# A change to a kernel

A Trainium2 kernel in raw Bass. Each change is traced through the code before it is run; then its result is given, and at the end why.

## The inputs

From the reference program:

~~~python
kernel_name = 'mk_conv_seq_d2_conv_nhwc256_r4_d6868b'
~~~

The reference program's inputs, by name, type and shape:

~~~text
x: float32 [1, 64, 64, 64]
L0_conv_sin_i: float32 [1, 64, 16]
L0_conv_cos_i: float32 [1, 64, 16]
L0_conv_sin_j: float32 [1, 64, 16]
L0_conv_cos_j: float32 [1, 64, 16]
L0_conv_gia: float32 [64]
L0_conv_bia: float32 [64]
L0_conv_gib: float32 [64]
L0_conv_bib: float32 [64]
L0_conv_Wq_i: float32 [64, 64]
L0_conv_Wkv_i: float32 [64, 128]
L0_conv_Wo_i: float32 [64, 64]
L0_conv_bo_i: float32 [64]
L0_conv_gja: float32 [64]
L0_conv_bja: float32 [64]
L0_conv_gjb: float32 [64]
L0_conv_bjb: float32 [64]
L0_conv_Wq_j: float32 [64, 64]
L0_conv_Wkv_j: float32 [64, 128]
L0_conv_Wo_j: float32 [64, 64]
L0_conv_bo_j: float32 [64]
L1_conv_ln1_w: float32 [64]
L1_conv_ln1_b: float32 [64]
L1_conv_in_proj_w: float32 [328, 64]
L1_conv_conv_w: float32 [192, 4]
L1_conv_conv_b: float32 [192]
L1_conv_dt_bias: float32 [8]
L1_conv_A_log: float32 [8]
L1_conv_D_param: float32 [8]
L1_conv_ssm_norm_w: float32 [128]
L1_conv_out_proj_w: float32 [64, 128]
L1_conv_ff_g: float32 [64]
L1_conv_ff_v: float32 [64, 64]
L1_conv_ff_b: float32 [64]
L1_conv_ln2_w: float32 [64]
L1_conv_ln2_b: float32 [64]
L1_conv_fc1_g: float32 [64]
L1_conv_fc1_v: float32 [64, 64]
L1_conv_fc1_b: float32 [64]
L1_conv_fc2_g: float32 [64]
L1_conv_fc2_v: float32 [64, 64]
L1_conv_fc2_b: float32 [64]
~~~

## The kernel

This version passes the check below. Parts that the changes do not touch are left out, as marked.

~~~python
from contextlib import ExitStack
import numpy as np
import concourse.bass as bass
from concourse import mybir
F32 = mybir.dt.float32
ALU = mybir.AluOpType
ACT = mybir.ActivationFunctionType
AX = mybir.AxisListType.X
P = 128
GRID = 64
DIM = 64
HEADS, HD = 4, 16
SSM_H, SSM_P, STATE = 8, 16, 32
INNER = SSM_H * SSM_P
LN_EPS = 1e-5
TILES = GRID // 2
CT = 8
CHUNKS = TILES // CT
CW = CT * GRID
ATT_CHUNKS = 2 * CHUNKS
UNITS = 2 * ATT_CHUNKS
# ... lines 22 to 28 stand in the diff
COLS = dict(ga_j=1, ba_j=1, gb_j=1, bb_j=1, ga_i=1, ba_i=1, gb_i=1, bb_i=1, bo_j=1, bo_i=1, ln1_w=1,
            ln1_b=1, ln2_w=1, ln2_b=1, ff_g=1, ff_b=1, fc1_g=1, fc1_b=1, fc2_g=1, fc2_b=1, conv_bbc=1)
def offsets(widths):
    at, out = 0, {}
    for name, w in widths.items():
# ... lines 34 to 57 stand in the diff
        c += [("ut", q) for q in range(CHUNKS) if UT_STEP[q] == n]
        c += [("xt", q) for q in range(CHUNKS) if XT_STEP[q] == n]
        c += [("xp", k) for k, at in enumerate(XP_STEP) if at == n]
        steps[n] = (a, b, c)
    return steps
GROUPS = ((0, 8), (8, 16), (16, 24), (24, 28), (28, 32))
# ... lines 64 to 68 left out
SSM_STEPS = 41
# ... lines 70 to 73 left out
def ssm_uses():
    before = [("bc", 0), ("z0", 0), ("z1", 0)]
    steps = {m: [] for m in range(SSM_STEPS)}
# ... lines 77 to 85 left out
    for o in range(len(GROUPS)):
        for kind, at in zip(("f1", "f2", "fo"), MLP_STEPS[o]):
            steps[at].append((kind, o))
        steps[NORM_STEP[o]].append(("ht", o))
    return before, steps
def ring_plan(order, tail_at, scan_at):
# ... lines 92 to 102 stand in the diff
            turn = banks[0] + 1
        side.append(banks[0] if banks else 0)
        before.append([u for u in dict.fromkeys(held[b] for b in banks) if u])
# ... lines 106 to 108 left out
def build(nc, x, consts, params, cols, out):
# ... lines 110 to 126 left out
    with ExitStack() as ctx:
        def sb(name, shape, where=ctx):
            return where.enter_context(nc.sbuf_tensor(name, shape, F32))
        def sem(name):
            return ctx.enter_context(nc.semaphore(name))
        ring = ctx.enter_context(nc.psum_tensor("ring", [P, 3 * CW], F32))
        score = ctx.enter_context(nc.psum_tensor("score", [P, 2 * CW], F32))
        p_turn = ctx.enter_context(nc.psum_tensor("p_turn", [P, 2 * CW], F32))
        oz = ctx.enter_context(nc.psum_tensor("oz", [P, CW], F32))
        RING = [ring[:, CW * b:CW * b + CW] for b in range(3)]
        SCORE, PT = ([t[:, CW * b:CW * b + CW] for b in range(2)] for t in (score, p_turn))
        OUT, OUT_Z = oz[:, 0:CW // 2], oz[:, CW // 2:CW]
        DEC, YT = (SCORE[0], SCORE[1], oz[:, :]), PT
        GB = (RING[2][:, 0:4 * GRID], RING[2][:, 4 * GRID:8 * GRID])
# ... lines 141 to 146 left out
        def cst(name):
            return c_sb[:, co[name][0]:co[name][1]]
        def par(name):
            return p_sb[:, po[name][0]:po[name][1]]
        def col(name, a=0, b=P):
            return l_sb[a:b, lo[name][0]:lo[name][1]]
        eps_col = sb("eps_col", [P, 3])
        x_tok = sb("x_tok", [P, 16, 2 * DIM])
        back = sb("back", [P, 16, 2 * DIM])
        cen = sb("cen", [P, 2, CW])
        sqr = sb("sqr", [P, 2, CW])
        xhat = sb("xhat", [P, 2, CW])
        ln_s = sb("ln_s", [P, 2 * CHUNKS + len(GROUPS), CT])
        ln_n = sb("ln_n", [P, 2 * CHUNKS + len(GROUPS), CT])
        ln_v = sb("ln_v", [P, 2 * CHUNKS + len(GROUPS), CT])
        ln_l = sb("ln_l", [P, 2 * CHUNKS + len(GROUPS), CT])
# ... lines 163 to 170 stand in the diff
        w_bcb = sb("w_bcb", [P, 2 * STATE])
        w_ops = sb("w_ops", [P, 2 * P])
        w_ofd = sb("w_ofd", [P, 2, 2, DIM])
        nrm_q = sb("nrm_q", [P, 3, DIM])
# ... lines 175 to 182 left out
        att = ExitStack()
        xn_j = sb("xn_j", [P, TILES // 2, 2, GRID], att)
        xn_i = sb("xn_i", [P, GRID, TILES], att)
        q_rot = sb("q_rot", [P, 2, CW], att)
        k_bd = sb("k_bd", [P, 2, 2, CW], att)
        v_bd = sb("v_bd", [P, 2, CT * HEADS, 2 * HD], att)
# ... lines 189 to 193 left out
        z_inv = sb("z_inv", [P, 2, CW // 2], att)
        o_t = sb("o_t", [P, 2, CW], att)
        wo_b = sb("wo_b", [P, CW], att)
        wo_e = sb("wo_e", [P, CW], att)
        rot_cos = sb("rot_cos", [P, 2, CW], att)
# ... lines 199 to 205 stand in the diff
        ut_a = sb("ut_a", [P, TILES, 2, GRID], ssm)
        b_c = sb("b_c", [P, 2, CW], ssm)
        b_s = sb("b_s", [2 * STATE, 2, CW], ssm)
        c_s = sb("c_s", [2 * STATE, 2, CW], ssm)
        z_s = sb("z_s", [P, 2, 2, CT, GRID], ssm)
# ... lines 211 to 232 left out
        cols_in = sem("cols_in")
# ... lines 234 to 236 left out
        v_zeroed = sem("v_zeroed")
        sin_signed = sem("sin_signed")
        late_in = sem("late_in")
        mid_in = sem("mid_in")
        w_scaled = sem("w_scaled")
        bias_made = sem("bias_made")
        bias_here = sem("bias_here")
# ... lines 244 to 255 left out
        xn_ready = sem("xn_ready")
# ... lines 257 to 266 left out
        rotated = sem("rotated")
        k_swapped = sem("k_swapped")
        q_swapped = sem("q_swapped")
# ... lines 270 to 276 stand in the diff
        s_centred = sem("s_centred")
# ... lines 278 to 284 left out
        wo_biased = sem("wo_biased")
        wo_exped = sem("wo_exped")
        y_ready = sem("y_ready")
        y_turned = sem("y_turned")
# ... lines 289 to 330 left out
        xa_in = [sem(f"xa_in{q}") for q in range(CHUNKS)]
# ... lines 332 to 335 left out
        def filled(eng, use):
            r = ring_at[use]
            eng.wait_ge(ring_filled, r + 1)
            return bank_of(r)
# ... lines 340 to 347 stand in the diff
                "ht": (h_ready, g + 1), "f1": (f1_ready, g + 1), "f2": (f2_ready, g + 1),
                "fo": (o_added, g + 1), "fold": (w_out_ready, 1)}[kind]
            eng.wait_ge(signal, count)
# ... lines 351 to 366 left out
        def groups(ap):
            return ap.rearrange("p (a c) -> p a c", c=DIM)
        def xn_cols(d, c, r, a):
            rows = slice(64 * r, 64 * r + 64)
            if d == 0:
# ... lines 372 to 382 stand in the diff
            return ap.rearrange("p (s r j) -> p r s j", r=2, j=GRID // 2)
        def as_made(d, ap):
            if d == 0:
                return ap
            return ap.rearrange("p (r s j) -> p r s j", r=2, j=GRID // 2)
        def table_of(d, ap):
            return wide(ap) if d == 0 else ap.rearrange("p (t j) -> p t j", j=GRID)
        def wide(ap, n=CT):
            return ap.unsqueeze(1).broadcast_to([ap.shape[0], n, ap.shape[1]])
# ... lines 392 to 402 left out
        def _(sp):
            first, late = po["wqkv_i"][0], po["cos_i"][0]
            for a in range(CHUNKS):
                sp.dma_start(x_rows_of(a)[0:64, :], x_rows[0, :, CW * a:CW * a + CW]).then_inc(xa_in[a], 16)
                if a == 0:
                    sp.dma_start(p_sb[:, :first], params[:, :first]).then_inc(params_in, 16)
                    sp.dma_start(l_sb[:, :], cols).then_inc(cols_in, 16)
            sp.dma_start(p_sb[:, first:late], params[:, first:late]).then_inc(mid_in, 16)
# ... lines 411 to 421 stand in the diff
                for tau, ip in HALVES:
# ... lines 423 to 435 stand in the diff
                    sp.dma_start(part_of(back, q, tau, ip), turned_r[tau, ip, :, 4 * q:4 * q + 4]).then_inc(back_in[q], 16)
            sp.wait_ge(u_starts, 3)
            for q in range(CHUNKS):
                sp.wait_ge(u2_ready, q + 1)
                for dst, half, shift in ((ut_a, 1, 1), (ut_b, 0, 2), (ut_b, 1, 3)):
                    for m in range(2):
                        src = u2[64 * m:64 * m + 64, q, :].rearrange("p (t j) -> p t j", j=GRID)
                        sp.dma_start(dst[64 * half:64 * half + 64, CT * q:CT * q + CT, m, shift:GRID],
                                     src[:, :, 0:GRID - shift]).then_inc(ut_in[q], 16)
# ... lines 445 to 449 left out
            sp.wait_ge(out_done, 64 * len(GROUPS))
        @block.tensor
        def _(pe):
            def mm(dst, lhsT, rhs, start=True, stop=True):
                return pe.matmul(dst, lhsT, rhs, start=start, stop=stop, skip_group_check=True)
            def turn(dst, src, n=4):
                for k in range(n):
                    last = pe.transpose(dst[:, P * k:P * k + P], src[:, P * k:P * k + P], cst("ident"))
                return last
# ... lines 459 to 469 stand in the diff
            def take(use):
                r = ring_at[use]
                tail = 2 + len(DEC)
                if r >= tail_at + tail:
                    drained(pe, order[r - tail])
                elif r >= tail_at + 2:
                    pe.wait_ge(dec_exped, TILES)
                else:
                    for held in ring_before[r]:
                        drained(pe, held)
                return bank_of(r)
            def att_use(use):
# ... lines 482 to 484 left out
                    return
# ... lines 486 to 507 stand in the diff
                    last = mm(dst[:, :], par("wo_j" if d == 0 else "wo_i"), o_t[:, g % 2, :])
                elif kind == "yt":
                    pe.wait_ge(y_ready, g + 1)
                    for u in range(2):
                        for k in range(2):
                            last = pe.transpose(dst[:, P * (2 * k + u):P * (2 * k + u) + P],
                                                y_t[:, 0, g, P * (2 * u + k):P * (2 * u + k) + P], cst("ident"))
                elif kind == "fold":
                    pe.wait_ge(out_scaled, 1)
                    for hh in range(2):
                        last = mm(dst[:, DIM * hh:DIM * hh + DIM], w_ops[:, P * hh:P * hh + P], par("ff_vt"))
                last.then_inc(ring_filled, 1)
            def ssm_use(use):
# ... lines 521 to 571 left out
                elif kind == "f1":
                    w = in_chunk(c)
                    pe.wait_ge(h_ready, c + 1)
                    last = mm(dst[:, 0:w.stop - w.start], par("fc1_vt"), h_t[side(c)][:, w])
                elif kind == "f2":
                    w = in_chunk(c)
                    pe.wait_ge(f1_ready, c + 1)
                    last = mm(dst[:, 0:w.stop - w.start], par("fc2_vt"), f_1[side(c)][:, w])
                elif kind == "fo":
                    pe.wait_ge(f2_ready, c + 1)
                    last = turn(dst, f_2[:, side(c), in_chunk(c)], (GROUPS[c][1] - GROUPS[c][0]) // 2)
# ... lines 583 to 589 stand in the diff
            for n in range(ATT_STEPS):
                if n < UNITS:
                    g, u = divmod(n, 2)
                    if u == 0:
                        pe.wait_ge(q_ready, g + 1)
                        pe.wait_ge(k_ready, 2 * g + 2)
                    if n >= 1:
                        pe.wait_ge(s_centred, n)
                    for k in range(2):
                        for m in range(2):
                            at = CW // 2 * u + P * k + GRID * m
                            for a in range(2):
                                for hp in range(2):
                                    rows = slice(64 * a + 32 * hp, 64 * a + 32 * hp + 32)
                                    dst = SCORE[hp][64 * a:64 * a + 64, 256 * k:256 * k + 256]
                                    last = mm(dst.rearrange("p (r m j) -> p m r j", r=2, m=2)[:, m], q_rot[rows, g % 2, at:at + GRID],
                                              k_bd[rows, g % 2, :, at:at + GRID])
                    last.then_inc(scored, 1)
                for use in att_slots[n][0]:
                    att_use(use)
# ... lines 610 to 615 stand in the diff
                        turn(PT[hp], prob[:, e % 2, 4 * hp:4 * hp + 4, :].rearrange("p k n -> p (k n)")).then_inc(p_turned, 1)
                for use in att_slots[n][1]:
                    att_use(use)
                if 1 <= n <= UNITS:
# ... lines 620 to 622 left out
                    if u == 0:
                        pe.wait_ge(v_ready, 2 * g + 2)
# ... lines 625 to 696 left out
        def ln_vector_a(v, m):
            ln_mean(v, m)
            ln_centre(v, m)
        def ln_source(m):
            return x_tiles(*ln_tiles(m)) if m >= CHUNKS else x_rows_of(m)
        def ln_mean(v, m):
            src = ln_source(m)
            n, w = ln_shape(m)
            v.tensor_reduce(ln_s[:, m, 0:n], groups(src), AX, ALU.add).then_inc(ln_sum, 1)
            v.wait_ge(ln_sum, m + 1)
            v.tensor_scalar(ln_n[:, m, 0:n], ln_s[:, m, 0:n], -1.0 / DIM, None, ALU.mult).then_inc(ln_negmean, 1)
        def ln_centre(v, m):
            src = ln_source(m)
            n, w = ln_shape(m)
            v.wait_ge(ln_negmean, m + 1)
            v.tensor_tensor(groups(cen[:, m % 2, 0:w]), groups(src), deep(ln_n[:, m, 0:n], DIM), ALU.add).then_inc(ln_centred, 1)
        def ln_scalar_a(a, m):
            n, w = ln_shape(m)
            a.wait_ge(ln_centred, m + 1)
            if m >= 2:
                a.wait_ge(ln_var, m - 1)
            a.activation(sqr[:, m % 2, 0:w], cen[:, m % 2, 0:w], ACT.Square).then_inc(ln_squared, 1)
        def ln_vector_b(v, m):
            n, w = ln_shape(m)
            v.wait_ge(ln_squared, m + 1)
            v.tensor_reduce(ln_v[:, m, 0:n], groups(sqr[:, m % 2, 0:w]), AX, ALU.add).then_inc(ln_var, 1)
        def ln_scalar_b(a, m):
            n, w = ln_shape(m)
            a.wait_ge(ln_var, m + 1)
            a.activation(ln_l[:, m, 0:n], ln_v[:, m, 0:n], ACT.Ln, bias=eps_col[:, 0:1], scale=1.0 / DIM).then_inc(ln_log, 1)
            a.wait_ge(ln_log, m + 1)
            a.activation(ln_r[:, m, 0:n], ln_l[:, m, 0:n], ACT.Exp, scale=-0.5).then_inc(ln_rstd, 1)
        def ln_vector_c(v, m):
            n, w = ln_shape(m)
            v.wait_ge(ln_rstd, m + 1)
            if m >= 2:
                wait_ln_turned(v, m - 2)
            v.tensor_tensor(groups(xhat[:, m % 2, 0:w]), groups(cen[:, m % 2, 0:w]), deep(ln_r[:, m, 0:n], DIM), ALU.mult)\
# ... lines 735 to 749 stand in the diff
        @block.vector
        def _(v):
            v.memset(eps_col[:, 0:1], LN_EPS)
            v.memset(eps_col[:, 1:2], 4 * LN_EPS)
# ... lines 754 to 766 stand in the diff
            v.wait_ge(params_in, 16)
            def late_weights():
                v.wait_ge(late_in, 16)
                v.wait_ge(cols_in, 16)
                v.tensor_tensor(w_ops[:, :], par("w_out"), par("norm_w"), ALU.mult).then_inc(out_scaled, 1)
                for k, n in enumerate(("ff", "fc1", "fc2")):
                    v.tensor_tensor(nrm_q[:, k, :], par(f"{n}_v"), par(f"{n}_v"), ALU.mult).then_inc(nrm_sq, 1)
                v.wait_ge(nrm_sq, 3)
                v.tensor_reduce(nrm_s[:, :], nrm_q[:, :, :], AX, ALU.add).then_inc(nrm_sum, 1)
                v.tensor_scalar(d_half[:, :], par("d_par"), 0.5, None, ALU.mult).then_inc(d_ready, 1)
                v.tensor_tensor(w_xdt[:, 0:INNER], par("w_xbc")[:, 0:INNER], par("tap_a")[:, 0:INNER], ALU.mult).then_inc(taps_ready, 1)
                v.tensor_copy(w_xdt[:, INNER:INNER + SSM_H], par("w_dt")).then_inc(taps_ready, 1)
                v.tensor_tensor(w_xb[:, :], par("w_xbc")[:, 0:INNER], par("tap_b")[:, 0:INNER], ALU.mult).then_inc(taps_ready, 1)
                v.tensor_tensor(w_bca[:, :], par("w_xbc")[:, INNER:], par("tap_a")[:, INNER:], ALU.mult).then_inc(taps_ready, 1)
                v.tensor_tensor(w_bcb[:, :], par("w_xbc")[:, INNER:], par("tap_b")[:, INNER:], ALU.mult).then_inc(taps_ready, 1)
            def late_scales():
                v.wait_ge(nrm_rs, 1)
                for k, n in enumerate(("ff", "fc1", "fc2")):
                    v.tensor_tensor(nrm_g[:, k:k + 1], nrm_r[:, k:k + 1], col(f"{n}_g"), ALU.mult).then_inc(nrm_ready, 1)
                v.wait_ge(a_exped, 1)
                v.tensor_scalar(a_neg[:, :], a_exp[:, :], -1.0, None, ALU.mult).then_inc(a_ready, 1)
                v.wait_ge(d_ready, 1)
                v.tensor_tensor(d_ident[:, :, :], wide(cst("ident2"), SSM_H), deep(d_half[:, :], GRID), ALU.mult)\
                    .then_inc(d_ident_ready, 1)
# ... lines 791 to 793 left out
            def softplus_a(part):
                T, F = dt_slices(part)
                v.wait_ge(dtv_ready, DT_PARTS[part][1] // 2)
                v.scalar_tensor_tensor(T[1], T[0], -1.0, T[0], ALU.mult, ALU.max).then_inc(dt_chain, 1)
            def softplus_b(part):
                T, F = dt_slices(part)
# ... lines 800 to 803 left out
            def softplus_c(part):
                T, F = dt_slices(part)
# ... lines 806 to 817 left out
            def xp_use(n):
                src = filled(v, ("xp", n))[:, 0:2 * (INNER + SSM_H)].rearrange("p (t w) -> p t w", t=2)
                v.wait_ge(y_turned, CHUNKS)
                v.tensor_tensor(xv[:, 2 * n:2 * n + 2, :], src[:, :, 0:INNER], wide(par("conv_bx"), 2), ALU.add).then_inc(xv_ready, 1)
                v.tensor_tensor(dt_tmp[:, 0, 2 * SSM_H * n:2 * SSM_H * (n + 1)].rearrange("p (t h) -> p t h", t=2),
                                src[:, :, INNER:INNER + SSM_H], wide(par("dt_bias"), 2), ALU.add).then_inc(dtv_ready, 1)
            def att_use(use):
                kind, g = use
                if kind in ("k", "q"):
                    slot = ("k", "q").index(kind)
                    filled(v, use)
# ... lines 829 to 843 stand in the diff
                    v.scalar_tensor_tensor(x_of(0, g), src[:, :], 0.5, flat_back[g], ALU.mult, ALU.add).then_inc(x1_ready, 1)
                    v.wait_ge(x1_ready, g + 1)
                    ln_vector_a(v, CHUNKS + g)
                elif kind == "xp":
                    xp_use(g)
                elif kind == "fold":
                    src = filled(v, use)
                    for hh in range(2):
                        for s in range(2):
                            last = v.tensor_scalar(w_ofd[:, hh, s, :], src[:, DIM * hh:DIM * hh + DIM],
                                                   cst("sp_mask")[:, s:s + 1], None, ALU.mult)
# ... lines 855 to 876 stand in the diff
                    v.tensor_reduce(s_max[:, n % 2, :], sc, AX, ALU.max).then_inc(s_maxed, 1)
                e = n - 2
                if 0 <= e < UNITS:
# ... lines 880 to 883 left out
                    v.tensor_tensor(o_t[:, g % 2, CW // 2 * u:CW // 2 * (u + 1)], OUT, z_inv[:, e % 2, :], ALU.mult).then_inc(o_ready, 1)
                if n < UNITS:
                    v.wait_ge(s_maxed, n + 1)
                    if n >= 2:
                        v.wait_ge(exped, n - 1)
# ... lines 889 to 921 stand in the diff
                    v.memset(ut_b[64:128, :, :, 0:3], 0.0).then_inc(u_starts, 1)
# ... lines 923 to 928 left out
            def z_use(use):
                hh, c = int(use[0][1]), use[1]
                src = filled(v, use)
# ... lines 932 to 1019 left out
        def _(a):
# ... lines 1021 to 1029 left out
            def late_weights():
                a.wait_ge(late_in, 16)
                a.activation(a_exp[:, :], par("a_log"), ACT.Exp).then_inc(a_exped, 1)
                a.wait_ge(nrm_sum, 1)
                a.activation(nrm_l[:, :], nrm_s[:, :], ACT.Ln).then_inc(nrm_log, 1)
                a.wait_ge(nrm_log, 1)
                a.activation(nrm_r[:, :], nrm_l[:, :], ACT.Exp, scale=-0.5).then_inc(nrm_rs, 1)
            def att_use(use):
# ... lines 1038 to 1058 stand in the diff
                    a.activation(xn_j[:, 4 * g:4 * g + 4, :, :].rearrange("p k h i -> p (k h i)"), src[:, :], ACT.Identity)\
                        .then_inc(xn_ready, 1)
                elif kind == "wo":
# ... lines 1062 to 1070 stand in the diff
                    a.activation(e, src, ACT.Exp, bias=bias).then_inc(wo_exped, 1)
                    a.wait_ge(wo_exped, g + 1)
                    a.activation(b, src, ACT.Relu, bias=bias).then_inc(wo_biased, 1)
                elif kind == "ut":
                    src = filled(a, use)
                    a.wait_ge(turned_out, 64 * CHUNKS)
                    a.activation(u2[:, g, :], src[:, :], ACT.Identity, bias=col("ln1_b"), scale=col("ln1_w")).then_inc(u2_ready, 1)
# ... lines 1078 to 1085 left out
            def softplus_a(part):
# ... lines 1087 to 1089 left out
                a.activation(dt_fin[:, 0, cols_of], dt_tmp[:, 1, cols_of], ACT.Exp, scale=-1.0).then_inc(dt_act, 1)
            def softplus_b(part):
                cols_of = slice(SSM_H * DT_PARTS[part][0], SSM_H * DT_PARTS[part][1])
                a.wait_ge(dt_chain, 6 * part + 2)
                a.activation(dt_tmp[:, 2, cols_of], dt_fin[:, 1, cols_of], ACT.Ln).then_inc(dt_act, 1)
# ... lines 1095 to 1109 stand in the diff
                    if e >= 2:
                        a.wait_ge(av_done, e - 1)
                    for hp in range(2):
                        a.wait_ge(p_turned, 2 * e + hp + 1)
                        a.activation(prob_t[:, e % 2, 4 * hp:4 * hp + 4, :].rearrange("p k n -> p (k n)"), PT[hp], ACT.Identity)\
# ... lines 1115 to 1122 stand in the diff
                        a.wait_ge(p_turned, 2 * n - 2)
                    a.activation(prob[:, n % 2, :, :].rearrange("p k n -> p (k n)"),
                                 s_cen[:, n % 2, :, :].rearrange("p h j -> p (h j)"), ACT.Exp).then_inc(exped, 1)
                if 0 <= e < UNITS:
                    a.wait_ge(av_done, e + 1)
                    a.activation(z_log[:, e % 2, :], OUT_Z, ACT.Ln).then_inc(z_logged, 1)
                    a.wait_ge(z_logged, e + 1)
# ... lines 1130 to 1139 stand in the diff
                if n == DT_STEP:
# ... lines 1141 to 1243 left out
        def _(gp):
# ... lines 1245 to 1253 stand in the diff
            gp.tensor_scalar(sin_s[0][:, :], par("sin_j"), cst("swap_sign"), None, ALU.mult).then_inc(sin_signed, 1)
            def rotary(g):
                if g >= 2:
                    gp.wait_ge(k_ready, 2 * g)
                k_sum(gp, g)
                gp.wait_ge(k_added, g + 1)
                if g >= 2:
                    gp.wait_ge(scored, 2 * (g - 1))
                for r in range(2):
                    k_mask(gp, g, r)
                q_sum(gp, g)
            def copy_xn(q):
# ... lines 1266 to 1275 stand in the diff
                rotary(g)
                if g < 3:
                    copy_xn(g + 1)
                if g == 2:
                    gp.wait_ge(late_in, 16)
                    gp.tensor_scalar(sin_s[1][:, :], par("sin_i"), cst("swap_sign"), None, ALU.mult).then_inc(sin_signed, 1)
            gp.wait_ge(q_ready, ATT_CHUNKS)
# ... lines 1283 to 1328 left out
    row = np.arange(P)
    half, pos = row // 64, row % 64
    def put(name, value):
        c[:, co[name][0]:co[name][1]] = value
# ... lines 1333 to 1342 left out
    sp = row // SSM_P % 2
# ... lines 1344 to 1346 left out
def stack(*rows):
    a = np.concatenate(rows, axis=0)
    return np.concatenate([a, np.zeros((P - a.shape[0], a.shape[1]), a.dtype)], axis=0)
# ... lines 1350 to 1352 left out
def pack(inp):
# ... lines 1354 to 1359 left out
    def put(name, value):
        p[:, po[name][0]:po[name][1]] = value
    def put_col(name, value):
        c[:value.shape[0], lo[name][0]] = value
    pair = np.arange(HD) ^ 1
# ... lines 1365 to 1372 stand in the diff
        put(f"cos_{d}", np.tile(l0(f"cos_{d}")[0].T[:, at], (2 * HEADS, 1)))
        put(f"sin_{d}", np.tile(l0(f"sin_{d}")[0].T[pair][:, at], (2 * HEADS, 1)))
        for k in ("ga", "ba", "gb", "bb"):
            put_col(f"{k}_{d}", np.tile(l0(k[0] + d + k[1]), 2))
# ... lines 1377 to 1419 left out
~~~

## The check

Each version is built for the chip and then run in the instruction-level simulator with its race detector on. The run must end, and the outputs must be finite and agree with the reference within bounds. A version can fail by a data race, a semaphore race, a deadlock, NaN or inf, wrong values, a read of memory that it has not written, or a refusal by the build. The simulator fills memory that was never written with NaN and refuses most reads of bytes that still belong to an earlier tile.

## Change 1, to the kernel above

~~~diff
--- before.py
+++ after.py
@@ -22,7 +22,7 @@
 ATT_STEPS = 26
 CONSTS = dict(ident=P, swap_sign=1, head_mask=2, v_mask=2 * HD, tri=GRID, tri_quarter=GRID,
               later=P, ident2=GRID, mean_bd=P, sp_mask=2)
-PARAMS = dict(wqkv_j=3 * DIM, cos_j=GRID, sin_j=GRID, wqkv_i=3 * DIM, wo_j=P, wo_i=P,
+PARAMS = dict(wqkv_j=5 * DIM, cos_j=GRID, sin_j=GRID, wqkv_i=3 * DIM, wo_j=P, wo_i=P, v_wide_j=P, v_wide_i=P,
               cos_i=CW, sin_i=CW, w_xbc=INNER + 2 * STATE, tap_a=INNER + 2 * STATE, tap_b=INNER + 2 * STATE,
               w_dt=SSM_H, w_z=2 * P, w_out=2 * P, norm_w=2 * P, ff_vt=DIM, fc1_vt=P, fc2_vt=P,
               ff_v=DIM, fc1_v=DIM, fc2_v=DIM, conv_bx=INNER, dt_bias=SSM_H, a_log=SSM_H, d_par=SSM_H)
@@ -34,24 +34,26 @@
         out[name] = (at, at + w)
         at += w
     return out, at
-FOLD_STEP = 4
+FOLD_STEP = 8
+WEIGHTS = (dict(q=0, qs=1, k=2, ks=3, v=4), dict(q=0, k=1, v=2))
+BIASES = (0, 5)
 XT_STEP = (16, 17, 18, 20)
 UT_STEP = (18, 19, 20, 22)
 XP_STEP = (19, 19, 20, 20, 21, 21, 22, 22)
 def attention_uses():
-    steps = {-1: ([("xr", 0), ("k", 0), ("q", 0), ("xr", 1), ("v", 0), ("vt", 0)], [], [])}
+    steps = {-1: ([("xr", 0), ("k", 0), ("q", 0), ("v", 0), ("xr", 1), ("k", 1)], [], [])}
     for n in range(ATT_STEPS):
         g, odd = divmod(n, 2)
-        if n == 0:
-            a, b, c = [("k", 1)], [], []
-        elif n == 1:
-            a, b, c = [("xr", 2), ("q", 1)], [("v", 1)], [("k", 2), ("xr", 3)]
+        if n == 1:
+            a, b, c = [], [], [("xr", 2), ("k", 2)]
         elif n == 2:
-            a, b, c = [("vt", 1), ("q", 2)], [("v", 2)], [("k", 3)]
+            a, b, c = [], [("q", 2)], [("v", 1), ("xr", 3)]
+        elif n == 3:
+            a, b, c = [], [("k", 3)], [("bo", 0)]
         elif odd:
-            a, b, c = [("vt", g + 1)], [("q", g + 2)], []
+            a, b, c = [("wo", g - 2)] if g - 2 < ATT_CHUNKS - 1 else [], [("k", g + 2)], []
         else:
-            a, b, c = [("wo", g - 2)], [("v", g + 1)], [("k", g + 2), ("yt", g - 3)]
+            a, b, c = [("wo", g - 2)] if g - 2 == ATT_CHUNKS - 1 else [], [("q", g + 1)], [("v", g), ("yt", g - 3)] if n else []
         a, b, c = ([(kind, k) for kind, k in uses if 0 <= k < (CHUNKS if kind == "yt" else ATT_CHUNKS)] for uses in (a, b, c))
         if n == FOLD_STEP:
             c.append(("fold", 0))
@@ -92,11 +94,11 @@
     side, before, held, turn = [], [], [None, None, None], 0
     for r, use in enumerate(order[:tail_at + 2]):
         kind = use[0]
-        if use == ("q", 0):
+        if use in (("q", 0), ("k", 1)):
             banks = ()
         elif kind in ("k", "q", "v"):
             banks = (0, 1)
-        elif kind in ("xr", "vt", "wo", "yt", "fold"):
+        elif kind in ("xr", "wo", "yt", "fold", "bo"):
             banks = (2,)
         else:
             banks = (turn % (3 if r < scan_at else 2),)
@@ -163,8 +165,9 @@
         ln_r = sb("ln_r", [P, 2 * CHUNKS + len(GROUPS), CT])
         y_t = sb("y_t", [P, 2, CHUNKS, CW])
         sin_s = [sb("sin_s0", [P, GRID]), sb("sin_s1", [P, CW])]
-        w_att = [sb(f"w_att{d}", [P, 3 * DIM]) for d in range(2)]
-        b_att = sb("b_att", [P, 6])
+        w_att = [sb(f"w_att{d}", [P, len(WEIGHTS[d]) * DIM]) for d in range(2)]
+        b_att = sb("b_att", [P, 8])
+        bo_v = sb("bo_v", [P, 2])
         w_xdt = sb("w_xdt", [P, INNER + SSM_H])
         w_xb = sb("w_xb", [P, INNER])
         w_bca = sb("w_bca", [P, 2 * STATE])
@@ -199,7 +202,7 @@
         rot_sin = sb("rot_sin", [P, 2, CW], att)
         rot_swap = sb("rot_swap", [P, 2, CW], att)
         k_rot = sb("k_rot", [P, CW], att)
-        v_sb = sb("v_sb", [P, CW], att)
+        spare = sb("spare", [P, CW], att)
         y_tok = sb("y_tok", [P, CHUNKS, CW], att)
         att.close()
         ssm = ExitStack()
@@ -270,7 +273,7 @@
         q_ready = sem("q_ready")
         k_added = sem("k_added")
         k_ready = sem("k_ready")
-        v_copied = sem("v_copied")
+        bo_ready = sem("bo_ready")
         v_ready = sem("v_ready")
         scored = sem("scored")
         s_maxed = sem("s_maxed")
@@ -340,8 +343,8 @@
         def drained(eng, use):
             kind, g = use
             signal, count = {
-                "xr": (xn_ready, g + 1), "v": (v_copied, g + 1), "k": (rotated, 4 * g + 2), "q": (rotated, 4 * g + 4),
-                "vt": (v_ready, 2 * g + 2), "wo": (wo_biased, g + 1), "yt": (y_turned, g + 1),
+                "xr": (xn_ready, g + 1), "v": (v_ready, 2 * g + 2), "k": (rotated, 4 * g + 2), "q": (rotated, 4 * g + 4),
+                "bo": (bo_ready, 2), "wo": (wo_biased, g + 1), "yt": (y_turned, g + 1),
                 "xt": (x1_ready, g + 1), "ut": (u2_ready, g + 1), "bc": (bc_biased, g + 1),
                 "z0": (z_ready, 2 * g + 1), "z1": (z_ready, 2 * g + 2), "xp": (dtv_ready, g + 1),
                 "ms": (rms_logged, g + 1), "op": (y_normed, g + 1), "yo": (z1_ready, g + 1),
@@ -372,11 +375,20 @@
                 return xn_j[rows, 4 * c + 2 * a:4 * c + 2 * a + 2, :, :].rearrange("p k m i -> p (k m i)")
             return xn_i[rows, 16 * c:16 * c + 16, :].rearrange("p (w a m) k -> p a w (m k)", a=2, m=2)[:, a]
         def pair_of(use):
-            return score if use == ("q", 0) else ring
+            return {("q", 0): score, ("k", 1): p_turn}.get(use, ring)
         def middle(use):
             return pair_of(use)[:, CW // 2:3 * CW // 2]
         def half_of(use, r):
             return pair_of(use)[:, CW // 2 * (r + 1):CW // 2 * (r + 2)]
+        def outer_half(use, r):
+            return pair_of(use)[:, 3 * CW // 2 * r:3 * CW // 2 * r + CW // 2]
+        def outer(use):
+            return pair_of(use)[:, 0:2 * CW].rearrange("p (x n) -> p x n", x=4)[:, 0:4:3, :].rearrange("p r (t j) -> p r t j", j=GRID)
+        def weight(ap, d, name):
+            return ap[:, DIM * WEIGHTS[d][name]:DIM * WEIGHTS[d][name] + DIM]
+        def bias_at(d, name):
+            at = BIASES[d] + WEIGHTS[d][name]
+            return b_att[:, at:at + 1]
         def in_order(d, ap):
             if d == 0:
                 return ap
@@ -411,11 +423,10 @@
             sp.dma_start(p_sb[:, late:], params[:, late:]).then_inc(late_in, 16)
             def swap(g, slot):
                 sp.wait_ge(rotated, 4 * g + 2 * slot + 2)
-                if g >= 1:
-                    sp.wait_ge((k_added, q_ready)[slot], g)
+                sp.wait_ge((k_added, q_ready)[slot], g)
                 for odd in range(2):
                     sp.dma_start(rot_swap[odd:P:2, slot, :], rot_sin[1 - odd:P:2, slot, :]).then_inc((k_swapped, q_swapped)[slot], 16)
-            for g in range(CHUNKS):
+            for g in range(1, CHUNKS):
                 swap(g, 0)
                 swap(g, 1)
             for q in range(CHUNKS):
@@ -423,13 +434,13 @@
                     sp.dma_start(part_of(x_tok, q, tau, ip), x_v[tau, ip, :, 4 * q:4 * q + 4]).then_inc(x_in, 16)
             for g in range(CHUNKS):
                 swap(CHUNKS + g, 0)
+                swap(CHUNKS + g, 1)
                 sp.wait_ge(y_turned, g + 1)
                 for a in range(2):
                     for m in range(2):
                         sp.dma_start(turned_w[a, m, g],
                                      y_tok[64 * a:64 * a + 64, g, :].rearrange("p (k m c) -> p k m c", k=4, m=2)[:, :, m, :])\
                             .then_inc(turned_out, 16)
-                swap(CHUNKS + g, 1)
             sp.wait_ge(turned_out, 64 * CHUNKS)
             for q in range(CHUNKS):
                 for tau, ip in HALVES:
@@ -459,11 +470,17 @@
             pe.wait_ge(cols_in, 16)
             pe.wait_ge(params_in, 16)
             def biases(d):
-                for k, which in enumerate(("ba", "bb", "bb")):
-                    for m in range(2):
+                w = par("wqkv_" + "ji"[d])
+                for name in WEIGHTS[d]:
+                    at = BIASES[d] + WEIGHTS[d][name]
+                    b = col(("ba_" if name in ("q", "qs") else "bb_") + "ji"[d])
+                    for m in range(2 if name != "v" else 0):
                         rows = slice(64 * m, 64 * m + 64)
-                        last = mm(oz[rows, 3 * d + k:3 * d + k + 1], par("wqkv_" + "ji"[d])[rows, DIM * k:DIM * k + DIM],
-                                  col(which + "_" + "ji"[d])[rows, :])
+                        last = mm(oz[rows, at:at + 1], weight(w, d, name)[rows, :], b[rows, :])
+                if d == 1:
+                    for e in range(2):
+                        at = BIASES[e] + WEIGHTS[e]["v"]
+                        last = mm(oz[:, at:at + 1], par("v_wide_" + "ji"[e])[0:64, :], col("bb_" + "ji"[e])[0:64, :])
                 last.then_inc(bias_made, 1)
             biases(0)
             pe.wait_ge(ident_in, 16)
@@ -486,22 +503,46 @@
                 dst = take(use)
                 d, c = divmod(g, CHUNKS)
                 if kind in ("q", "k", "v"):
-                    at = DIM * ("q", "k", "v").index(kind)
                     pe.wait_ge(w_scaled, 2 * d + 2)
                     if d == 0:
                         pe.wait_ge(xn_ready, c + 1)
                     else:
                         pe.wait_ge(xi_ready, CHUNKS)
+                if kind in ("q", "k"):
                     for r in range(2):
                         for a in range(2):
-                            last = mm(half_of(use, r)[64 * a:64 * a + 64, :], w_att[d][64 * r:64 * r + 64, at:at + DIM],
+                            last = mm(half_of(use, r)[64 * a:64 * a + 64, :], weight(w_att[d][64 * r:64 * r + 64, :], d, kind),
                                       xn_cols(d, c, r, a))
+                    if g == 0:
+                        for r in range(2):
+                            for a in range(2):
+                                last = mm(outer_half(use, r)[64 * a:64 * a + 64, :],
+                                          weight(w_att[d][64 * r:64 * r + 64, :], d, kind + "s"), xn_cols(d, c, r, a))
+                elif kind == "v" and d == 0:
+                    for k in range(2):
+                        for a in range(2):
+                            for u in range(2):
+                                last = mm(half_of(use, u)[:, DIM * (2 * k + a):DIM * (2 * k + a) + DIM],
+                                          xn_cols(0, c, u, a)[:, P * k:P * k + P], weight(w_att[d][64 * u:64 * u + 64, :], d, "v"))
+                elif kind == "v":
+                    for u in range(2):
+                        for k in range(2):
+                            for a in range(2):
+                                for m in range(2):
+                                    for r in range(2):
+                                        row = 64 * m + 32 * r
+                                        last = mm(half_of(use, u)[row:row + 32, DIM * (2 * k + a):DIM * (2 * k + a) + DIM],
+                                                  xn_i[64 * r:64 * r + 64, 16 * c + 8 * u + 4 * k + 2 * a + m, :],
+                                                  weight(w_att[d][64 * r:64 * r + 64, :], d, "v"))
                 elif kind == "xr":
                     pe.wait_ge(ln_done, g + 1)
                     last = turn(dst, xhat[:, g % 2, :])
-                elif kind == "vt":
-                    pe.wait_ge(v_copied, g + 1)
-                    last = turn(dst, v_sb[:, :])
+                elif kind == "bo":
+                    pe.wait_ge(mid_in, 16)
+                    pe.wait_ge(bias_here, 2)
+                    for d in range(2):
+                        at = BIASES[d] + WEIGHTS[d]["v"]
+                        last = mm(dst[:, d:d + 1], par("wo_" + "ji"[d]), b_att[:, at:at + 1])
                 elif kind == "wo":
                     pe.wait_ge(o_ready, 2 * g + 2)
                     pe.wait_ge(mid_in, 16)
@@ -583,7 +624,7 @@
                 last.then_inc(ring_filled, 1)
             for use in att_steps[-1]:
                 att_use(use)
-                if use == ("vt", 0):
+                if use == ("v", 0):
                     pe.wait_ge(mid_in, 16)
                     biases(1)
             pe.wait_ge(consts_in, 16)
@@ -610,6 +651,8 @@
                 if 1 <= n <= UNITS:
                     e = n - 1
                     pe.wait_ge(exped, e + 1)
+                    if e == 0:
+                        drained(pe, ("k", 1))
                     for hp in range(2):
                         if e >= 1:
                             pe.wait_ge(p_copied, 2 * e + hp - 1)
@@ -735,15 +778,19 @@
                 .then_inc(ln_done, 1)
         def k_sum(engine, g):
             d = g // CHUNKS
-            engine.wait_ge(k_swapped, 32 * g + 32)
+            if g >= 1:
+                engine.wait_ge(k_swapped, 32 * g)
             engine.wait_ge(rotated, 4 * g + 2)
-            engine.tensor_tensor(in_order(d, k_rot[:, :]), as_made(d, rot_cos[:, 0, :]), as_made(d, rot_swap[:, 0, :]), ALU.add)\
+            engine.tensor_tensor(in_order(d, k_rot[:, :]), as_made(d, rot_cos[:, 0, :]), as_made(d, rot_swap[:, 0, :]),
+                                 ALU.add if g else ALU.subtract)\
                 .then_inc(k_added, 1)
         def q_sum(engine, g):
             d = g // CHUNKS
-            engine.wait_ge(q_swapped, 32 * g + 32)
+            if g >= 1:
+                engine.wait_ge(q_swapped, 32 * g)
             engine.wait_ge(rotated, 4 * g + 4)
-            engine.tensor_tensor(in_order(d, q_rot[:, g % 2, :]), as_made(d, rot_cos[:, 1, :]), as_made(d, rot_swap[:, 1, :]), ALU.add)\
+            engine.tensor_tensor(in_order(d, q_rot[:, g % 2, :]), as_made(d, rot_cos[:, 1, :]), as_made(d, rot_swap[:, 1, :]),
+                                 ALU.add if g else ALU.subtract)\
                 .then_inc(q_ready, 1)
         def k_mask(engine, g, r):
             engine.tensor_scalar(k_bd[:, g % 2, r, :], k_rot[:, :], cst("head_mask")[:, r:r + 1], None, ALU.mult).then_inc(k_ready, 1)
@@ -754,13 +801,13 @@
             v.memset(eps_col[:, 2:3], 0.0).then_inc(eps_set, 1)
             v.wait_ge(xa_in[0], 32)
             ln_vector_a(v, 0)
-            v.wait_ge(xa_in[1], 32)
-            ln_mean(v, 1)
             ln_vector_b(v, 0)
-            ln_centre(v, 1)
             ln_vector_c(v, 0)
             v.wait_ge(bias_made, 1)
-            v.tensor_copy(b_att[:, 0:3], oz[:, 0:3]).then_inc(bias_here, 1)
+            v.tensor_copy(b_att[:, 0:4], oz[:, 0:4]).then_inc(bias_here, 1)
+            v.wait_ge(xa_in[1], 32)
+            ln_vector_a(v, 1)
+            ln_vector_b(v, 1)
             v.wait_ge(sin_signed, 1)
             v.wait_ge(bias_here, 1)
             v.wait_ge(consts_in, 16)
@@ -829,15 +876,28 @@
                     d = g // CHUNKS
                     if g >= 1:
                         v.wait_ge((k_added, q_ready)[slot], g)
-                        v.wait_ge((k_swapped, q_swapped)[slot], 32 * g)
+                    if g >= 2:
+                        v.wait_ge((k_swapped, q_swapped)[slot], 32 * (g - 1))
                     if d == 1:
                         v.wait_ge(sin_signed, 2)
                         v.wait_ge(late_in, 16)
-                    bias = b_att[:, 3 * d + 1 - slot:3 * d + 2 - slot]
-                    for dst, table in ((rot_cos, par("cos_" + "ji"[d])), (rot_sin, sin_s[d][:, :])):
-                        v.scalar_tensor_tensor(dst[:, slot, :].rearrange("p (t j) -> p t j", j=GRID),
-                                               middle(use).rearrange("p (t j) -> p t j", j=GRID), bias, table_of(d, table),
+                    bias = bias_at(d, kind)
+                    v.scalar_tensor_tensor(rot_cos[:, slot, :].rearrange("p (t j) -> p t j", j=GRID),
+                                           middle(use).rearrange("p (t j) -> p t j", j=GRID), bias, table_of(d, par("cos_" + "ji"[d])),
+                                           ALU.add, ALU.mult).then_inc(rotated, 1)
+                    if g >= 1:
+                        v.scalar_tensor_tensor(rot_sin[:, slot, :].rearrange("p (t j) -> p t j", j=GRID),
+                                               middle(use).rearrange("p (t j) -> p t j", j=GRID), bias, table_of(d, sin_s[d][:, :]),
                                                ALU.add, ALU.mult).then_inc(rotated, 1)
+                    else:
+                        v.scalar_tensor_tensor(rot_swap[:, slot, :].rearrange("p (r t j) -> p r t j", r=2, j=GRID), outer(use),
+                                               bias_at(d, kind + "s"),
+                                               sin_s[0][:, :].unsqueeze(1).unsqueeze(1).broadcast_to([P, 2, CT // 2, GRID]),
+                                               ALU.add, ALU.mult).then_inc(rotated, 1)
+                elif kind == "bo":
+                    src = filled(v, use)
+                    for d in range(2):
+                        v.tensor_tensor(bo_v[:, d:d + 1], src[:, d:d + 1], col("bo_" + "ji"[d]), ALU.add).then_inc(bo_ready, 1)
                 elif kind == "xt":
                     src = filled(v, use)
                     v.wait_ge(x_halved, g + 1)
@@ -855,22 +915,14 @@
                     last.then_inc(w_out_ready, 1)
             for use in att_steps[-1]:
                 att_use(use)
+                if use == ("k", 0):
+                    k_sum(v, 0)
+                    ln_vector_c(v, 1)
                 if use == ("q", 0):
-                    ln_vector_b(v, 1)
-                    ln_vector_c(v, 1)
-                    v.wait_ge(xa_in[2], 32)
-                    ln_vector_a(v, 2)
-                    k_sum(v, 0)
-                    v.wait_ge(k_added, 1)
-                    k_mask(v, 0, 1)
                     q_sum(v, 0)
-                    v.wait_ge(bias_made, 2)
-                    v.tensor_copy(b_att[:, 3:6], oz[:, 3:6]).then_inc(bias_here, 1)
+            v.wait_ge(bias_made, 2)
+            v.tensor_copy(b_att[:, 4:8], oz[:, 4:8]).then_inc(bias_here, 1)
             for n in range(ATT_STEPS):
-                if n == FOLD_STEP - 1:
-                    late_weights()
-                if n == FOLD_STEP + 1:
-                    late_scales()
                 if n < UNITS:
                     v.wait_ge(scored, n + 1)
                     sc = score[:, :].rearrange("p (h j) -> p h j", j=GRID)
@@ -889,33 +941,39 @@
                     v.tensor_tensor(s_cen[:, n % 2, :, :], sc, deep(s_max[:, n % 2, :], GRID), ALU.subtract)\
                         .then_inc(s_centred, 1)
                 if n == 1:
-                    ln_vector_b(v, 3)
+                    ln_vector_c(v, 2)
+                    v.wait_ge(xa_in[3], 32)
+                    ln_vector_a(v, 3)
                 for use in att_steps[n]:
                     if use[0] in ("k", "q"):
                         att_use(use)
-                    if use == ("q", 1):
-                        ln_vector_c(v, 3)
                 if n == 0:
+                    v.wait_ge(xa_in[2], 32)
+                    ln_vector_a(v, 2)
                     ln_vector_b(v, 2)
-                    ln_vector_c(v, 2)
-                    v.wait_ge(xa_in[3], 32)
-                    ln_vector_a(v, 3)
+                if n == 2:
+                    ln_vector_b(v, 3)
+                    ln_vector_c(v, 3)
                 g, odd = divmod(n, 2)
-                if odd and 0 <= g - 2 < ATT_CHUNKS:
-                    c = g - 2
+                c = g - 2
+                if (0 <= c < ATT_CHUNKS - 1) if odd else c == ATT_CHUNKS - 1:
                     v.wait_ge(wo_biased, c + 1)
                     v.scalar_tensor_tensor(y_t[:, c // CHUNKS, c % CHUNKS, :], wo_e[:, :], 1.0, wo_b[:, :], ALU.min, ALU.add)\
                         .then_inc(y_ready, 1)
                 for use in att_steps[n]:
                     if use[0] not in ("k", "q"):
                         att_use(use)
+                if n == FOLD_STEP - 1:
+                    late_weights()
+                if n == FOLD_STEP + 1:
+                    late_scales()
                 for q in range(CHUNKS):
                     if n == XT_STEP[q] + 1:
                         ln_vector_b(v, CHUNKS + q)
                     if n == UT_STEP[q] - 1:
                         ln_vector_c(v, CHUNKS + q)
                 if n == XT_STEP[0] + 1:
-                    filled(v, ("vt", ATT_CHUNKS - 1))
+                    filled(v, ("v", ATT_CHUNKS - 1))
                     v.wait_ge(turned_out, 64 * CHUNKS)
                     v.memset(ut_a[64:128, :, :, 0:1], 0.0).then_inc(u_starts, 1)
                     v.memset(ut_b[0:64, :, :, 0:2], 0.0).then_inc(u_starts, 1)
@@ -1038,21 +1096,13 @@
                 kind, g = use
                 if kind == "v":
                     filled(a, use)
-                    d = g // CHUNKS
-                    if g >= 1:
-                        filled(a, ("vt", g - 1))
-                    a.wait_ge(bias_here, 1 + d)
-                    a.activation(in_order(d, v_sb[:, :]), as_made(d, middle(use)), ACT.Identity,
-                                 bias=b_att[:, 3 * d + 2:3 * d + 3]).then_inc(v_copied, 1)
-                elif kind == "vt":
-                    src = filled(a, use)
                     if g >= 2:
                         a.wait_ge(av_done, 2 * (g - 2) + 2)
                     else:
                         a.wait_ge(v_zeroed, 1)
                     for m in range(2):
                         rows = slice(64 * m, 64 * m + 64)
-                        a.activation(v_bd[rows, g % 2, :, HD * m:HD * m + HD], src[rows, :].rearrange("p (t d) -> p t d", d=HD),
+                        a.activation(v_bd[rows, g % 2, :, HD * m:HD * m + HD], middle(use)[rows, :].rearrange("p (t d) -> p t d", d=HD),
                                      ACT.Identity).then_inc(v_ready, 1)
                 elif kind == "xr":
                     src = filled(a, use)
@@ -1062,9 +1112,9 @@
                     src = filled(a, use)
                     if g >= 1:
                         a.wait_ge(y_ready, g)
-                    bias = col("bo_" + "ji"[g // CHUNKS])
+                    bias = bo_v[:, g // CHUNKS:g // CHUNKS + 1]
                     e, b = wo_e[:, :], wo_b[:, :]
-                    a.wait_ge(cols_in, 16)
+                    a.wait_ge(bo_ready, 2)
                     if g >= CHUNKS:
                         src = src.rearrange("p (k r j) -> p k r j", k=CT, r=2)
                         e, b = (ap.rearrange("p (k j r) -> p k r j", k=CT, r=2) for ap in (e, b))
@@ -1095,15 +1145,18 @@
                 a.wait_ge(dt_act, 3 * part + 2)
                 a.activation(dt_tmp[:, 4, cols_of], dt_tmp[:, 2, cols_of], ACT.Exp, scale=-1.0).then_inc(dt_act, 1)
             for use in att_steps[-1]:
-                if use == ("xr", 1):
+                if use == ("k", 0):
                     ln_scalar_a(a, 1)
                     ln_scalar_b(a, 1)
-                if use == ("vt", 0):
-                    ln_scalar_a(a, 2)
                     a.wait_ge(consts_in, 16)
                     a.wait_ge(k_added, 1)
-                    a.activation(k_bd[:, 0, 0, :], k_rot[:, :], ACT.Identity, scale=cst("head_mask")[:, 0:1]).then_inc(k_ready, 1)
-                att_use(use)
+                    for r in range(2):
+                        a.activation(k_bd[:, 0, r, :], k_rot[:, :], ACT.Identity, scale=cst("head_mask")[:, r:r + 1]).then_inc(k_ready, 1)
+                if use == ("xr", 1):
+                    att_use(use)
+                    att_use(("v", 0))
+                elif use != ("v", 0):
+                    att_use(use)
             for n in range(ATT_STEPS):
                 e = n - 1
                 if 0 <= e < UNITS:
@@ -1115,8 +1168,6 @@
                             .then_inc(p_copied, 1)
                 for use in att_slots[n][0] + att_slots[n][1]:
                     att_use(use)
-                if n == 1:
-                    ln_scalar_b(a, 3)
                 if n < UNITS:
                     a.wait_ge(s_centred, n + 1)
                     if n >= 2:
@@ -1130,10 +1181,14 @@
                     if e >= 2:
                         a.wait_ge(o_ready, e - 1)
                     a.activation(z_inv[:, e % 2, :], z_log[:, e % 2, :], ACT.Exp, scale=-1.0).then_inc(z_inverted, 1)
+                if n == 2:
+                    ln_scalar_b(a, 3)
                 for use in att_slots[n][2]:
                     att_use(use)
                 if n == 0:
+                    ln_scalar_a(a, 2)
                     ln_scalar_b(a, 2)
+                if n == 1:
                     ln_scalar_a(a, 3)
                 if n == FOLD_STEP:
                     late_weights()
@@ -1245,9 +1300,9 @@
             gp.wait_ge(params_in, 16)
             gp.wait_ge(cols_in, 16)
             def scale_weights(d):
-                n = "ji"[d]
-                gp.tensor_scalar(w_att[d][:, 0:DIM], par(f"wqkv_{n}")[:, 0:DIM], col(f"ga_{n}"), None, ALU.mult).then_inc(w_scaled, 1)
-                gp.tensor_scalar(w_att[d][:, DIM:3 * DIM], par(f"wqkv_{n}")[:, DIM:3 * DIM], col(f"gb_{n}"), None, ALU.mult)\
+                n, mid, end = "ji"[d], DIM * WEIGHTS[d]["k"], DIM * len(WEIGHTS[d])
+                gp.tensor_scalar(w_att[d][:, 0:mid], par(f"wqkv_{n}")[:, 0:mid], col(f"ga_{n}"), None, ALU.mult).then_inc(w_scaled, 1)
+                gp.tensor_scalar(w_att[d][:, mid:end], par(f"wqkv_{n}")[:, mid:end], col(f"gb_{n}"), None, ALU.mult)\
                     .then_inc(w_scaled, 1)
             scale_weights(0)
             gp.wait_ge(consts_in, 16)
@@ -1266,10 +1321,10 @@
                 gp.wait_ge(xn_ready, q + 1)
                 gp.tensor_copy(xn_i[:, :, :].rearrange("p i (h k) -> p k h i", h=2)[:, 4 * q:4 * q + 4], xn_j[:, 4 * q:4 * q + 4, :, :])\
                     .then_inc(xi_ready, 1)
-            copy_xn(0)
+            gp.memset(v_bd[:, :, :, :], 0.0).then_inc(v_zeroed, 1)
             gp.wait_ge(mid_in, 16)
             scale_weights(1)
-            gp.memset(v_bd[:, :, :, :], 0.0).then_inc(v_zeroed, 1)
+            copy_xn(0)
             copy_xn(1)
             gp.wait_ge(k_ready, 2)
             for g in range(1, ATT_CHUNKS):
@@ -1365,8 +1420,10 @@
     for d in "ji":
         wq, wkv = l0(f"Wq_{d}"), l0(f"Wkv_{d}")
         wk, wv = wkv[:, :DIM], wkv[:, DIM:]
-        w = np.concatenate([wq, wk, wv], 1)
+        swap = np.arange(DIM) ^ 1
+        w = np.concatenate([wq, wq[:, swap], wk, wk[:, swap], wv] if d == "j" else [wq, wk, wv], 1)
         put(f"wqkv_{d}", np.concatenate([w, w], 0))
+        put(f"v_wide_{d}", stack(np.repeat(wv.reshape(DIM, HEADS, 1, HD), 2, axis=2).reshape(DIM, P)))
         wo = l0(f"Wo_{d}").reshape(HD, HEADS, DIM).transpose(1, 0, 2).reshape(DIM, DIM)
         put(f"wo_{d}", two(wo).reshape(2, HEADS, HD, P).transpose(1, 0, 2, 3).reshape(P, P))
         at = np.arange(GRID) if d == "j" else np.concatenate([np.tile(np.arange(r, GRID, 2), CT) for r in range(2)])
~~~

### Trace

1. Hunks in order.
- PARAMS: `wqkv_j` widens to 5*DIM; `v_wide_j` and `v_wide_i` are added.
- Schedule: `FOLD_STEP` 8, tables `WEIGHTS` and `BIASES`, new `attention_uses`; kind "vt" goes, "bo" comes.
- `ring_plan`: ("k",1) takes no ring bank; "bo" takes bank 2.
- Buffers: `w_att`, `b_att` [P,8], `bo_v`; `v_sb` becomes `spare`. Semaphore `v_copied` becomes `bo_ready`.
- `drained` and helpers: `outer`, `weight`, `bias_at`; ("k",1) lives in `p_turn`.
- SP: swaps start at g=1; the second swap moves ahead of `y_turned`.
- PE: biases, swapped weights at g=0, v made already turned, "bo" matmuls, a drain before `PT`.
- DVE, ACT, GpSimd: first rotation without swap DMAs, layer norms and late weights moved, v copied straight to `v_bd`.
- Packing: swapped columns, `v_wide`.

2. Schedule by hand. Step -1: xr0,k0,q0,v0,xr1,k1. n=0: q1. n=1: xr2,k2. n=2: q2,v1,xr3. n=3: k3,bo. n=4: q3,v2. n=5: wo0,k4. n=6: q4,v3,yt0. n=14: v7. n=17: wo6. n=18: wo7. Each of k, q, v, wo appears for g=0..7. `rotated` therefore rises k0=2, q0=4, k1=6, q1=8, k2=10, q2=12, matching `4*g+2` and `4*g+4`.

3. Do biases land where they are read? `biases(0)` writes oz columns 0..3; `biases(1)` writes 5,6, then 4 and 7 through `v_wide`. DVE copies 0:4, later 4:8. Could PE write oz while DVE reads 0:4? `biases(1)` follows v0, whose take drains k0 (`rotated` 2), and DVE raises that after `v.wait_ge(bias_here, 1)`. The first AV write to oz follows `s_centred` 1, which follows the second copy. `v_wide` lies between `wqkv_i` and `cos_i`, so `mid_in` covers it.

4. Is the second b_att copy complete before DVE uses column 6 at k4? There is no direct wait. PE waits `bias_here` 2 at "bo" (n=3), and k4's `ring_filled` comes later, which DVE awaits. This also orders the same-engine read, where the Trainium skill's vector page says program order alone is not enough.

5. PSUM for k0: `half_of` covers 256..511 and 512..767, `outer_half` 0..255 and 768..1023. Row tile r writes only bank r. `outer` selects quarters 0 and 3 as r=0,1, t=4, j=64; the broadcast table is [P,2,4,64] and the output [P,512]. One PSUM tensor input only. q0 in `score` is freed by `q_ready` 1. k1 in `p_turn` is freed by `drained(pe, ("k", 1))`, `rotated` 6, before the first PT write.

6. Rotation at g=0. The old value at p is x[pair]*sin[p]*sign[pair]. The new is x[pair]*sin[pair]*sign[p], subtracted. Equal if sin is equal within a pair and the sign alternates. The sin table's making and `swap_sign`'s values are left out; ordinary pairwise rotary tables satisfy both. This remains an assumption.

7. Swap counts. swap(1,0) brings `k_swapped` to 32; GpSimd `k_sum(1)` awaits 32*1; DVE at g=2 awaits 32*1 before rewriting rot_sin; g=7 awaits 192, GpSimd 224. For rot_swap, the swap awaits `k_added >= g`, so `k_sum(g-1)` has read it. k_bd slot 0: ACT raises `k_ready` to 2, GpSimd waits 2 before overwriting k_rot at g=1. GpSimd `q_sum(1)` needs `rotated` 8, and DVE q1 waits `q_ready` 1, so increments from two engines are ordered.

8. v layout, d=0: old turn put half r, block k, at 128*(2r+k)+64a+dim with partitions (m,i). New: 256u+64*(2k+a), the same. Row tile u writes bank u. d=1: index 16c+8u+4k+2a+m equals 16c+4w+2a+m with w=2u+k; partition 64m+32r+j matches the old `in_order`. The maximum index is 63.

9. In the d=1 form, row tiles r=0 and 1 both write bank u. Is that a collision? r=0 writes quadrants 0 and 2, r=1 quadrants 1 and 3. The PSUM page of the Trainium skill measures the TensorE collision within one bank × quadrant, though its quoted guide is stricter about row tiles sharing a bank. The score matmuls already put row tiles 64a + 32hp into one `SCORE[hp]` bank at separate quadrants; here too quadrants never meet. No accumulation is used, so `first_mm` clearing does no harm.

10. v's bias: dropped before attention, added as wo^T·bv. `v_wide` columns run head*32+m*16+d, the same as `wo` partitions. "bo" reads b_att columns 4 and 7; DVE adds `col("bo_")`. DVE has no own `cols_in` wait by n=3, but PE waited for it before `bias_made`, which DVE awaits. ACT's first wo is at n=5, after `bo_ready` 2.

11. Startup cycles? DVE `ln_vector_b(1)` needs ACT's square for m=1, which ACT issues after xr0; xr0 needs only `ln_done` 1, already raised. ACT then waits `k_added` 1, from DVE after k0. DVE's `ln_vector_c(1)` needs `ln_rstd` 2, raised before that ACT wait. ACT does xr1 then v0, while PE fills v0 then xr1; v0's own waits need nothing from ACT except `xn_ready` 1. `v_zeroed` now comes early on GpSimd. q1's take awaits `v_ready` 2, supplied. No cycle.

12. n=0: DVE centres m=2, ACT squares, DVE sums, ACT logs; n=1: DVE finishes m=2 before k2, PE fills xr2 before k2. n=2: ACT `ln_scalar_b(3)` needs `ln_var` 4, from DVE after q2; PE fills q2 in slot 1, before ACT's wait matters. xr3 follows. GpSimd copies 2 and 3 fall after rotary 1 and 2. None blocks backwards.

13. A middle trip, n=6: q4 drains k4 (`rotated` 18), v3 drains q4 (20); `av_done` 4 is from n=4. SP runs both swaps of chunk 4, then `y_turned` 1, needed before chunk 5's swap for scores at n=10; yt0 is at n=6. Open path.

14. Output end: wo7 at n=18, y at n=18 by the even branch only. o_t reuse at n=2g+2 follows DVE's `wo_biased` wait at 2g+1. Fold at 8 needs `out_scaled` from DVE's n=7. The aliasing `ut_a` memset at n=17 waits `filled(v, ("v", 7))`, the last xn_i read. `spare` keeps the later offsets.

15. Space grows about 2 KiB; the total cannot be formed. GpSimd scale ranges 0:128 and 128:320 (d=0), 0:64 and 64:192 (d=1) fit the weights.

16. Nothing printed fails. The riskiest new access is k1 in `p_turn`, closed by `drained(pe, ("k", 1))`; the residual doubts are the sin pairing and the shared bank in the d=1 v matmuls. A pass is forecast.

Verdict before the run: it passes the check (chance of passing: 77 in 100).

### Result

The version was refused by the build.

~~~text
AssertionError: scalar_tensor_tensor: in1 lowers to [[64, 128], [0, 2], [0, 4], [1, 64]], which has 3 free dimensions of more than one element; the compiler back end takes at most two besides the partition dimension (contiguous dimensions merge: slice or rearrange the operand so that they do, or issue one scalar_tensor_tensor per outer index) (the compiler back end: "ScalarTensorTensor instruction requires 2D or 3D inputs")
  line 1474, in kernel: build(nc, out=out, **aps)
  line 797, in build: @block.vector
  line 917, in _: att_use(use)
  line 893, in att_use: v.scalar_tensor_tensor(rot_swap[:, slot, :].rearrange("p (r t j) -> p r t j", r=2, j=GRID), outer(use),
~~~

## Trying a fix

The message refuses the `scalar_tensor_tensor` into `rot_swap`, reached from `att_use(use)` at line 917. Its in1 is `sin_s[0]`, row length 64, unsqueezed twice and broadcast to `[P, 2, CT // 2, GRID]`. That gives the printed [64, 128], [0, 2], [0, 4], [1, 64]: three free dimensions, where two are allowed, and the two zero steps were not merged. Change 1 added this operand in the g = 0 branch; step 5 of the trace recounted the shape but did not hold it against a limit. One repair is to keep the half index out of the operand. One instruction per half does so: `outer_half(use, r)` is 256 contiguous columns, and `wide` makes a [P, 4, 64] table. Only the second may raise `rotated`, since `drained` and the sums count one there. Both k0 and q0 use this branch; `outer` becomes unused and goes.

~~~diff
--- before.py
+++ after.py
@@ -383,6 +383,4 @@
         def outer_half(use, r):
             return pair_of(use)[:, 3 * CW // 2 * r:3 * CW // 2 * r + CW // 2]
-        def outer(use):
-            return pair_of(use)[:, 0:2 * CW].rearrange("p (x n) -> p x n", x=4)[:, 0:4:3, :].rearrange("p r (t j) -> p r t j", j=GRID)
         def weight(ap, d, name):
             return ap[:, DIM * WEIGHTS[d][name]:DIM * WEIGHTS[d][name] + DIM]
@@ -891,8 +889,10 @@
                                                ALU.add, ALU.mult).then_inc(rotated, 1)
                     else:
-                        v.scalar_tensor_tensor(rot_swap[:, slot, :].rearrange("p (r t j) -> p r t j", r=2, j=GRID), outer(use),
-                                               bias_at(d, kind + "s"),
-                                               sin_s[0][:, :].unsqueeze(1).unsqueeze(1).broadcast_to([P, 2, CT // 2, GRID]),
-                                               ALU.add, ALU.mult).then_inc(rotated, 1)
+                        for r in range(2):
+                            last = v.scalar_tensor_tensor(
+                                rot_swap[:, slot, CW // 2 * r:CW // 2 * (r + 1)].rearrange("p (t j) -> p t j", j=GRID),
+                                outer_half(use, r).rearrange("p (t j) -> p t j", j=GRID),
+                                bias_at(d, kind + "s"), wide(sin_s[0][:, :], CT // 2), ALU.add, ALU.mult)
+                        last.then_inc(rotated, 1)
                 elif kind == "bo":
                     src = filled(v, use)
~~~

Each table now has free dimensions 4 and 64, the form `table_of` already gives the cosine product. `rotated` still reaches 2 and 4 at g = 0. The increment stands on the second of two Vector instructions, as the fold branch does with `last`. SBUF space is unchanged. The remaining risk is a fault that the build refusal hid: the sine pairing in left-out lines, a race or a deadlock in the new schedule, or the bank shared by the d = 1 v matmuls. Chance of passing: 80 in 100.

The patched version passed the check.

The pass confirms that both halves build with a two-dimensional table and that one increment, on the second, keeps the counts of `rotated`; the patched version was not run on a chip. The patch cures the fault for the check and adds no wait. It gives up the single instruction over both halves, so k0 and q0 each issue two for the product that goes into `rot_swap`. Removing `outer` was tidying that no run tested alone.

## Why change 1 failed

The rule comes from the build's message: a `scalar_tensor_tensor` operand may keep at most two free dimensions of more than one element once contiguous ones merge. A step of 0 cannot merge with a row of 64, and the printed list shows that the two steps of 0 were not merged with each other either, so three dimensions remain. The output and `outer(use)` do merge to two or fewer. Before the change, `table_of` gave the d = 0 sine product one broadcast dimension over that row, which stays within the limit.

On a chip. The build refuses this version, so no program exists and nothing reaches a chip.

The trace in hindsight. Step 5 went wrong. It wrote "the broadcast table is [P,2,4,64] and the output [P,512]. One PSUM tensor input only" and closed operand legality on matching shapes and the PSUM input count, without counting free dimensions after merging. The message gives the limit as one of the compiler back end, and no line of the printed code states it, so the exact refusal needed knowledge of that limit. The warning in the printed code was that the other `scalar_tensor_tensor` operands whose views are printed in full keep to two.

Step 6 left the sin pairing as an assumption and said that the sin table's making is left out, but its packing is printed: `.T[pair]` with `pair = np.arange(HD) ^ 1` permutes the table, which bears out the step's two formulas. Equality within a pair still depends on input values, and the alternating sign on `swap_sign`, whose values are not printed; the patched version keeps the same subtraction and its values passed.

Step 16's "Nothing printed fails" was false, since the in1 operand of the g=0 branch is printed. It named the `p_turn` access, the sin pairing and the shared bank in the d=1 v matmuls as the risks; the patched version changes none of them, and its run met no failure there.

To carry over. When a change gives `scalar_tensor_tensor` a new view as an operand, broadcast or not, write out its [step, count] list, merge what is contiguous, and count the free dimensions: more than two is refused, and a nested zero-step broadcast over a row makes three.
